# A change to a kernel

A Trainium2 kernel in raw Bass. Each change is traced through the code before it is run; then its result is given, and at the end why.

## The inputs

From the reference program:

~~~python
kernel_name = 'mk_conv_attn_hybrid_d2_conv_nhwc768_r4_7e7bc7'
~~~

The reference program's inputs, by name, type and shape:

~~~text
x: float32 [8, 32, 32, 192]
L0_conv_qkv_w: float32 [192, 576]
L0_conv_qkv_b: float32 [576]
L0_conv_proj_w: float32 [192, 192]
L0_conv_proj_b: float32 [192]
L0_conv_rel_pos_h: float32 [63, 16]
L0_conv_rel_pos_w: float32 [63, 16]
L1_attn_Wq: float32 [192, 192]
L1_attn_bq: float32 [192]
L1_attn_Wk: float32 [192, 192]
L1_attn_bk: float32 [192]
L1_attn_Wv: float32 [192, 192]
L1_attn_bv: float32 [192]
L1_ffn_W1: float32 [16, 192, 192]
L1_ffn_b1: float32 [16, 192]
L1_ffn_W2: float32 [16, 192, 192]
L1_ffn_b2: float32 [16, 192]
L1_ffn_Wg: float32 [16, 192]
L1_ffn_bg: float32 [16]
~~~

## The kernel

This version passes the check below. Parts that the changes do not touch are left out, as marked.

~~~python
from contextlib import ExitStack
import concourse.bass as bass
import numpy as np
from concourse import mybir
F32 = mybir.dt.float32
F16 = mybir.dt.float16
I32 = mybir.dt.int32
ALU = mybir.AluOpType
ACT = mybir.ActivationFunctionType
AX = mybir.AxisListType
P = 128
B, HI, WI, C = 8, 32, 32, 192
L = HI * WI
T = B * L
NH, HD = 12, 16
GH = 4
NG = NH // GH
STEPS = B * NG
CC = C // 2
KT = L // P
QH = L // 512
VW = 2 * HD
REL = HI + WI
PAIR = 2 * L
ROUNDS = T // PAIR
NCH = 3
GROUPS = 32
MAXSCALE = 64.0
E_N = 16
def make_identity(nc, pool, ident, done):
    nc.gpsimd.memset(ident[:, :], 0.0).then_inc(done, 1)
    pool.wait_ge(done, 1)
    nc.gpsimd.affine_select(out=ident[:, :], in_=ident[:, :], compare_op=ALU.not_equal, fill=1.0,
                            base=0, pattern=[[-1, P]], channel_multiplier=1).then_inc(done, 1)
def attention(nc, name, rel, scale, QK, RL, RLH, VN, OD, onehot_dram, head, early=None):
    QR = (3 if rel else 4) * HD
    R = QR + (2 * WI if rel else 0)
    RH = R + 1
    KR = RH + (8 if rel else 0)
    NA = 2 if rel else 1
    MR = 64
    BLK = QH * KT
    UNITS = GH * KT
    HALVES = 2 * UNITS
    PER_BLK = HALVES // BLK
    MAXBLK = BLK - 3
    EARLY = PER_BLK * (BLK - MAXBLK)
    ITERS = STEPS // 2
    with ExitStack() as ctx:
        def sb(n, shape, dt):
            return ctx.enter_context(nc.sbuf_tensor(f"{name}_{n}", shape, dt))
        def sem(n):
            return ctx.enter_context(nc.semaphore(f"{name}_{n}"))
# ... lines 54 to 61 left out
        KM = [head.KM, sb("kmax1", [P, 2, L], F16)]
        V = [sb(f"v{i}", [P, KT, GH, VW], F32) for i in range(2)]
        PT = sb("probs", [P, 2, GH, 512], F32)
        MX = [head.MX, sb("halfmax1", [P, UNITS, 2], F32)]
        MC, MT, ident = head.MC, head.MT, head.ident
        OT = sb("outT", [P, QH, 512], F32)
        RC = sb("recip", [P, 4 * GH, 1], F32)
        OS = sb("out", [P, QH, 4 * GH, HD], F32)
        psS = ctx.enter_context(nc.psum_tensor(f"{name}_psS", [P, 4, 512], F32))
        psR = ctx.enter_context(nc.psum_tensor(f"{name}_psR", [P, 3, 512], F32))
        psO = ctx.enter_context(nc.psum_tensor(f"{name}_psO", [P, 512], F32))
        const_done = sem("const_done")
        const_dma = sem("const_dma")
        const_km = [head.const_km, sem("const_km1")]
        loaded = [sem(f"loaded{i}") for i in range(2)]
        loadedm = [head.loadedm, sem("loadedm1")]
        relrow = [sem(f"relrow{c}") for c in range(2)]
        mrow = sem("mrow")
        scores = sem("scores")
        exped = sem("exped")
        pvdone = sem("pvdone")
        ring_full = sem("ring_full")
        ring_free = sem("ring_free")
        maxed = sem("maxed")
        otc = sem("otc")
        recips = sem("recips")
        paced = sem("paced")
        stored = [sem(f"stored{i}") for i in range(QH)]
        TERMS = ((0, 0), (0, 1), (1, 0)) if rel else ((0, 0), (0, 1), (1, 0), (1, 1))
        NLOAD = ((NA + 1) * 3 + NA * 3 + 2) if rel else 2 * 4 + 2
        NLOADM = 2 * (2 + 2 + 3) if rel else 2 * 2 * 4
        NROW = NA
        CONSTS = 16 * 2 * (11 if rel else 1)
        NREL = 6
        SCORES, PVS, HALFS = 2 * BLK, BLK, QH
        def jobs_of(u, first, last):
            after = [[] for _ in range(BLK + 1)]
            for blk in range(BLK):
                offset, j = (1, EARLY + PER_BLK * blk) if blk < MAXBLK else (2, PER_BLK * (blk - MAXBLK))
                if not (last and u + offset >= 2):
                    after[blk] += [("max", j + i, offset) for i in range(PER_BLK)]
            if not (last and u == 1):
                after[MAXBLK].insert(2, ("rows",))
            after[KT + 2].append(("back", 0, 0))
            if not (first and u == 0):
                after[2].append(("back", -1, 1))
            if last and u == 1:
                after[BLK].append(("back", 0, 1))
            return after
        FIRST = [("max", j, 0) for j in range(HALVES)] + [("rows",)] + [("max", j, 1) for j in range(EARLY)]
        PROLOGUE = len(FIRST)
        def number(first, last):
            at, out = 0, []
            for u in range(2):
                after = []
                for js in jobs_of(u, first, last):
                    after.append([(at + n, j) for n, j in enumerate(js)])
                    at += len(js)
                out.append(after)
            return out, at
        JOBS_FIRST, N_FIRST = number(True, False)
        JOBS, N_BODY = number(False, False)
        JOBS_LAST, _ = number(False, True)
        BASE0 = PROLOGUE
        BASE1 = PROLOGUE + N_FIRST
        def base_of(i):
            return BASE1 + (i - 1) * N_BODY
# ... lines 129 to 140 left out
        def max_of(j):
            r, half, p, qt = j % 2, j // 2 % 2, j // 4 % 2, j // 8
            return r, half, p, qt, r * 16 + p * 8 + qt
        block = ctx.enter_context(nc.Block())
# ... lines 145 to 163 left out
            def load_values(s, buf, part):
                x = slice(KT // 2 * part, KT // 2 * part + KT // 2)
                pool.dma_start(V[buf][:, x, :, :], VN[s][:, x, :, :]).then_inc(loaded[buf], 16)
# ... lines 167 to 207 left out
            def step(s, u, last):
                for blk in range(BLK):
                    pool.wait_ge(pvdone, s * PVS + blk + 2)
                    nc.gpsimd.sem_inc(paced, 1)
                    if not last:
                        load_maxima(s + 2, u, blk)
                    load(s + 1, 1 - u, blk)
# ... lines 215 to 220 left out
            def row_of_maxima(buf, free):
                sp.wait_ge(ring_free, free)
                for c in range(NA):
                    sp.dma_start(A[buf][c][R:R + 1, :, :].rearrange("o h (t q) -> o (h t) q", q=P), MT[:, :])\
                      .then_inc(mrow, 16)
# ... lines 226 to 231 left out
            def store(s, qh, base, n):
                sp.wait_ge(ring_free, base + n + 4)
                sp.dma_start(OD[s][:, 4 * qh:4 * qh + 4, :],
                             OS[:, qh, :, :].rearrange("p (t h) d -> p t (h d)", t=4)).then_inc(stored[qh], 16)
# ... lines 236 to 294 left out
        def _(pe):
            def job(jn, j, base, slot, free, buf, halves, rows):
                pe.wait_ge(ring_free, base + free)
                if j[0] == "max":
                    r, half, p, qt, _ = max_of(j[1])
                    b = (buf + j[2]) % 2
                    at = slice(64 * r, 64 * r + MR)
                    mm = nc.tensor.matmul(psR[:, slot, :], AM[b][half][at, p, P * qt:P * qt + P],
                                          KM[b][at, p, 512 * half:512 * half + 512], start=True, stop=True)
                elif j[0] == "rows":
                    pe.wait_ge(maxed, rows + 1)
                    mm = nc.tensor.transpose(psR[0:UNITS, slot, 0:P], MC[:, :], ident[:, :])
                else:
                    pe.wait_ge(otc, halves + QH * j[1] + j[2] + 2)
                    for qt in range(4):
                        mm = nc.tensor.transpose(psR[:, slot, P * qt:P * qt + P],
                                                 OT[:, j[2], P * qt:P * qt + P], ident[:, :])
                mm.then_inc(ring_full, 1)
            def scores_pair(buf, kt, qh, pair, n, pairs):
                pe.wait_ge(exped, pairs + n + 1)
                for j in range(2):
                    keys, queries = slice(P * kt, P * kt + P), slice(512 * qh, 512 * qh + 512)
                    h = 2 * pair + j
                    mm = nc.tensor.matmul(psS[:, (2 * n + j) % 4, :], K[buf][:, h, keys], A[buf][kt % NA][:, h, queries],
                                          start=True, stop=True)
                mm.then_inc(scores, 1)
            def pv(buf, blk, blks, halves):
                kt, qh = blk % KT, blk // KT
                pe.wait_ge(exped, 2 * (blks + blk + 1) + 2)
                if kt == 0:
                    pe.wait_ge(otc, halves + qh + 1)
                for h in range(GH):
                    mm = nc.tensor.matmul(psO[32 * h:32 * h + 32, :], V[buf][:, kt, h, :], PT[:, blk % 2, h, :],
                                          start=(kt == 0), stop=(kt == KT - 1))
                mm.then_inc(pvdone, 1)
            def step(i, u, jobs, base, first, last, slot, free):
                s = 2 * i + u
                blks, halves = s * BLK, s * QH
                pe.wait_ge(mrow, s * (16 * NROW) + 16 * NROW)
                pe.wait_ge(loaded[u], i * (16 * NLOAD) + 16 * NLOAD)
                for blk in range(BLK):
                    kt, qh = blk % KT, blk // KT
# ... lines 337 to 377 left out
        def _(act):
            head.wait_projected(act)
            nc.scalar.sem_inc(exped, 2)
            nc.scalar.sem_inc(otc, 1)
            def copy_out(s, qh, before):
                act.wait_ge(pvdone, s * PVS + KT * (qh + 1) + 2)
                if before is not None:
                    act.wait_ge(ring_free, before + 4)
                nc.scalar.copy(OT[:, qh, :], psO[:, :]).then_inc(otc, 1)
            def step(i, u, first, last, before):
                s = 2 * i + u
                for n in range(2 * BLK):
                    blk, pair = n // 2, n % 2
                    act.wait_ge(scores, s * SCORES + n + 1)
                    act.wait_ge(pvdone, s * PVS + blk + 1)
                    b0 = 2 * n % 4
                    nc.scalar.activation(PT[:, blk % 2, 2 * pair:2 * pair + 2, :], psS[:, b0:b0 + 2, :], ACT.Exp,
                                         scale=scale).then_inc(exped, 1)
                    if n == 1 and not (first and u == 0):
                        copy_out(s - 1, 1, before(u - 1, 1))
                    if n == 2 * KT + 1:
                        copy_out(s, 0, before(u, 0))
                if last and u == 1:
                    copy_out(s, 1, before(u, 1))
            def before_first(u, qh):
                if u == 0:
                    return None
                return BASE0 + back_number(JOBS_FIRST, 0, 0, 0) if qh == 0 else BASE0 + back_number(JOBS_FIRST, 1, -1, 1)
            def before_in(base, prior, prior_jobs, jobs):
                def f(u, qh):
                    if qh == 0:
                        return base + back_number(jobs, 0, 0, 0) if u == 1 else prior + back_number(prior_jobs, 1, 0, 0)
                    if u == -1:
                        return prior + back_number(prior_jobs, 1, -1, 1)
                    return base + back_number(jobs, u, -1, 1)
                return f
            for u in range(2):
                step(0, u, True, False, before_first)
            step_1 = before_in(base_of(1), BASE0, JOBS_FIRST, JOBS)
# ... lines 417 to 425 left out
        def _(dve):
            nc.vector.sem_inc(pvdone, 2)
            nc.vector.sem_inc(ring_free, 3)
            def job(jn, j, base, slot, buf, steps):
                dve.wait_ge(ring_full, base + jn + 1)
                if j[0] == "max":
                    r, half, p, qt, unit = max_of(j[1])
                    mx = MX[(buf + j[2]) % 2]
                    nc.vector.tensor_reduce(mx[:, unit, half:half + 1], psR[:, slot, :], AX.X, ALU.max)\
                        .then_inc(ring_free, 1)
                    if j[1] == HALVES - 1:
                        dve.wait_ge(ring_free, base + jn + 4)
                        nc.vector.tensor_tensor(MC[:, :], mx[:, :, 0], mx[:, :, 1], ALU.max).then_inc(maxed, 1)
                elif j[0] == "rows":
                    if steps is not None:
                        dve.wait_ge(mrow, steps * (16 * NROW) + 16 * NROW)
                    nc.vector.tensor_scalar(MT[:, :], psR[0:UNITS, slot, 0:P], -1.0 / MAXSCALE, None, ALU.mult)\
                        .then_inc(ring_free, 1)
                else:
                    qh, half = j[2], steps * QH + j[1] * QH + j[2]
                    o = psR[:, slot, :].rearrange("p (x v) -> p x v", v=VW)
                    dve.wait_ge(ring_free, base + jn + 3)
                    nc.vector.reciprocal(RC[:, :, :], o[:, :, HD:HD + 1]).then_inc(recips, 1)
                    dve.wait_ge(recips, half + 1)
                    dve.wait_ge(stored[qh], steps * 16 + (16 * j[1] + 16))
                    nc.vector.tensor_tensor(OS[:, qh, :, :], o[:, :, 0:HD], RC[:, :, :].to_broadcast([P, 4 * GH, HD]),
                                            ALU.mult).then_inc(ring_free, 1)
            for n, j in enumerate(FIRST):
                job(n, j, 0, first_slot(n), 0, None)
            def step(i, u, jobs, base, slot):
                for js in jobs[u]:
                    for jn, j in js:
                        job(jn, j, base, slot(jn), u, 2 * i + u)
            for u in range(2):
                step(0, u, JOBS_FIRST, BASE0, lambda n: first_slot(BASE0 + n))
            with dve.Fori(1, ITERS - 1) as i:
                for u in range(2):
# ... lines 463 to 468 stand in the diff
    RX = 8
    EPS = 1e-5
    with ExitStack() as ctx:
        def sb(n, shape, dt=F32):
            return ctx.enter_context(nc.sbuf_tensor(f"{name}_{n}", shape, dt))
        def ps(n, shape):
            return ctx.enter_context(nc.psum_tensor(f"{name}_{n}", shape, F32))
        def sem(n):
            return ctx.enter_context(nc.semaphore(f"{name}_{n}"))
        def stored():
            return [sb(f"half{i}", [P, NCH, PAIR], F16) for i in range(2)], sb("v", [P, NT, NH, VW])
        if not first:
            HL, VT = stored()
            X = sb("x", [P, NT, C])
        XN = sb("xnT", [CC, 2, PAIR])
        QF = sb("qk", [P, NCH, PAIR])
        if first:
            X = sb("xT", [CC, 2, PAIR])
        else:
            O = sb("attn", [P, NT, C])
            XM = sb("xm", [P, NT, C])
        WQK = sb("wqk", [CC, 2, 2 * C])
        WV = sb("wv", [CC, 2, C])
        BV2 = sb("bv", [P, 2 * C])
        if first:
            RT = sb("relT", [P, 2, 2 * HI - 1, GH])
            RTS = [sb(f"relThalf{i}", [P, 2, 2 * HI - 1, GH], F16) for i in range(2)]
# ... lines 496 to 498 left out
        SC = sb("sc", [P, NCH])
        psQ = ps("psQ", [P, 2, 512])
        psV = ps("psV", [P, 2, 512])
        psR = ps("psR", [P, 4, 512])
        PROJ = [psV[:, 0, :], psV[:, 1, :], psR[:, 0, :], psR[:, 1, :]]
# ... lines 504 to 517 left out
        if first:
# ... lines 519 to 525 left out
            HALF = sb("half", [CC, 4])
# ... lines 527 to 531 left out
            XS = range(0, HI, RX)
            BANKS = ([(g, hw, x0, 64 * g) for hw in range(2) for x0 in XS for g in range(2)] +
# ... lines 534 to 542 left out
        else:
            OTs = sb("attnT", [CC, 2, 2, P])
            WP = sb("wproj", [CC, 2, C])
# ... lines 546 to 549 left out
            HALF = sb("half", [P, NT])
            RS = sb("rstd", [P, NT])
            ident = sb("ident", [P, P])
# ... lines 553 to 596 left out
        block = ctx.enter_context(nc.Block())
        @block.sync
        def _(sp):
# ... lines 600 to 608 left out
            if first:
                sp.dma_start(G[:, :], CONST["group"]).then_inc(wload, 16)
                sp.wait_ge(preset, 3)
                for r in range(2):
                    for h in range(GH):
                        for hw in range(2):
                            row = 64 * r + HD * h
# ... lines 616 to 854 left out
        def _(dve):
# ... lines 856 to 921 left out
            def low_half(j, m, tokens=slice(0, PAIR)):
                dve.wait_ge(hi, j * NCH + m + 1)
                dve.wait_ge(qkst, j * 192 + 16)
                half = nc.vector.scalar_tensor_tensor(HL[1][:, m, tokens], QF[:, m, tokens], SC[:, m:m + 1],
# ... lines 926 to 982 left out
CM = C + 2
EMPTY = 1 << 20
def route(nc, name, early, ON, WG, BG, X3, SLOTS, TR, IXA):
    NT = PAIR // P
    EPS = 1e-5
    with ExitStack() as ctx:
        def sb(n, shape, dt=F32):
            return ctx.enter_context(nc.sbuf_tensor(f"{name}_{n}", shape, dt))
        def ps(n, shape):
            return ctx.enter_context(nc.psum_tensor(f"{name}_{n}", shape, F32))
        def sem(n):
            return ctx.enter_context(nc.semaphore(f"{name}_{n}"))
        XR = early.X
        Os = [early.O, sb("attn", [P, 2, NG, KT, GH * HD])]
        XT = sb("xT", [CC, 2, PAIR])
# ... lines 998 to 1000 left out
        HALF = sb("half", [P, NT, 1])
# ... lines 1002 to 1013 left out
        PW = sb("place", [P, NT, E_N])
# ... lines 1015 to 1018 left out
        TRI = sb("before", [P, P])
        ONE = sb("ones", [P, P])
        ident = sb("ident", [P, P])
# ... lines 1022 to 1060 left out
        NM = 4
# ... lines 1062 to 1064 left out
        block = ctx.enter_context(nc.Block())
# ... lines 1066 to 1176 left out
        def _(act):
            for r in range(ROUNDS):
                for n in range(NT // 2):
                    act.wait_ge(xtp, r * (NT // 2) + (n + 1))
                    for t in range(2):
                        a = nc.scalar.copy(XT[:, :, P * (2 * n + t):P * (2 * n + t + 1)],
                                           psT[0:CC, n % 4, 2 * P * t:2 * P * t + 2 * P]
                                           .rearrange("p (c t) -> p c t", c=2))
                    a.then_inc(xts, 1)
        @block.vector
        def _(dve):
# ... lines 1188 to 1190 left out
            def normalise(r):
                X, at = XR[:, tiles(r), :], r * NM
                dve.wait_ge(oload[r % 2], r // 2 * 96 + 96)
                for b in range(2):
                    x = X[:, KT * b:KT * b + KT, 0:C].rearrange("p t (g c) -> p t g c", g=NG)
                    ins = nc.vector.tensor_tensor(x, x, Os[r % 2][:, b].rearrange("p g t c -> p t g c"), ALU.add)
# ... lines 1197 to 1258 left out
            def step(at, ins):
                ins.then_inc(fin, 1)
                dve.wait_ge(fin, at)
# ... lines 1262 to 1283 left out
def experts(nc, name, X3, W, wl, WDONE, TLs, IXA, OUT):
# ... lines 1285 to 1288 left out
    with ExitStack() as ctx:
        def sb(n, shape, dt=F32):
            return ctx.enter_context(nc.sbuf_tensor(f"{name}_{n}", shape, dt))
        def ps(n, shape):
            return ctx.enter_context(nc.psum_tensor(f"{name}_{n}", shape, F32))
        def sem(n):
            return ctx.enter_context(nc.semaphore(f"{name}_{n}"))
# ... lines 1296 to 1298 left out
        XM = sb("xm", [P, 2, C])
        XT = sb("xmT", [CC + 1, 2, 2, P])
# ... lines 1301 to 1303 left out
        ident = sb("ident", [P, P])
# ... lines 1305 to 1312 left out
        free = sem("free")
# ... lines 1314 to 1323 left out
        block = ctx.enter_context(nc.Block())
        @block.gpsimd
        def _(pool):
# ... lines 1327 to 1340 left out
            for i in range(1):
# ... lines 1342 to 1357 left out
                nc.gpsimd.sem_inc(gate, 1)
        @block.tensor
        def _(pe):
            pe.wait_ge(made, 5)
            pe.wait_ge(wl, WDONE)
            def turn(dst, src, done):
                for c in range(2):
                    mm = nc.tensor.transpose(dst[0:CC, P * c:P * c + P], src[:, CC * c:CC * c + CC], ident[:, :])
                mm.then_inc(done, 1)
            def layer(dst, xT, w, e, done):
                for c in range(2):
                    k = CC + c
                    mm = nc.tensor.matmul(dst[:, 0:C], xT[0:k, c, :], w[0:k, c, bass.ds(e, 1), :]
                                          .rearrange("p o n -> p (o n)"), start=(c == 0), stop=(c == 1))
                mm.then_inc(done, 1)
# ... lines 1373 to 1397 left out
        def _(act):
            nc.scalar.sem_inc(xts, 2)
            nc.scalar.sem_inc(hs, 2)
            nc.scalar.sem_inc(hts, 2)
            act.wait_ge(made, 5)
            def to_sbuf(dst, src, done):
                nc.scalar.copy(dst[0:CC], src[0:CC, 0:2 * P].rearrange("p (c t) -> p c t", c=2)).then_inc(done, 1)
# ... lines 1405 to 1417 left out
                        act.wait_ge(htp, n + (m + 1))
                        act.wait_ge(yp, n + (m + 1))
                        to_sbuf(HT[:, m % 2], psG[:, m % 2, :], hts)
        @block.vector
        def _(dve):
            nc.vector.sem_inc(xtp, 2)
            nc.vector.sem_inc(hp, 2)
            nc.vector.sem_inc(yp, 2)
            nc.vector.sem_inc(ys, 2)
            for i in range(1):
                n = i * UN
                for k in range(UN + 4):
                    if k < UN:
                        q, p = k % NB, k % 2
                        dve.wait_ge(got[q], i * (16 * UN // NB) + 16 * (k // NB + 1))
                        dve.wait_ge(xtp, n + (k + 1))
                        nc.vector.tensor_scalar(XM[:, p, :], XG[:, q, 0:C], XG[:, q, C:C + 1], XG[:, q, C + 1:CM],
                                                ALU.subtract, ALU.mult).then_inc(xm, 1)
                    if k >= 4:
                        m = k - 4
                        dve.wait_ge(yp, n + (m + 1 + 2))
                        dve.wait_ge(free, n + (m + 1))
                        nc.vector.tensor_tensor(Y[:, m % NB, :], psY[:, m % 2, 0:C], XG[:, m % NB, 0:C], ALU.add)\
                            .then_inc(ys, 1)
class Head:
    def __init__(self, nc, ctx, name, rel, QK, RL, RLH, onehot):
        def sb(n, shape, dt):
            return ctx.enter_context(nc.sbuf_tensor(f"{name}_{n}", shape, dt))
# ... lines 1446 to 1459 stand in the diff
        self.LAST = 96 + (192 if rel else 0)
    def wait_projected(self, engine):
        engine.wait_ge(self.qkst, ROUNDS * 192 + 16)
# ... lines 1463 to 1484 stand in the diff
            for half in range(2):
                cols = slice(512 * half, 512 * half + 512)
                pool.dma_start(KM[at + WI:64 * r + 64, :, cols], every(onehot[16 * half:16 * half + 16, cols], 2))\
                    .then_inc(self.const_km, 16)
        pool.wait_ge(self.xst, 384 + 16)
        for r in range(2):
            at = 64 * r
            pool.dma_start(KM[at:at + HD, :, :], pair(0, 1, r)).then_inc(self.loadedm, 16)
            for half in range(2):
                am = self.AM[half]
                pool.dma_start(am[at:at + HD, :, :], pair(0, 0, r)).then_inc(self.loadedm, 16)
                pool.dma_start(am[at + HD:at + HD + WI, :, :],
                               self.RL[0, 0].rearrange("(k r p) t -> r k p t", p=2, r=2)[r]).then_inc(self.loadedm, 16)
                pool.dma_start(am[at + HD + WI:at + 64, :, :],
                               self.RLH[0].rearrange("x i (k r p) t -> i r x k (p t)", p=2, r=2)
                               [0, r, 4 * half:4 * half + 4]).then_inc(self.loadedm, 16)
class Early:
    per = 6
    XDONE = 16 * (STEPS // 2 - 1)
    WDONE = 16 * 6
    def __init__(self, nc, ctx, X2, weights):
        self.X = ctx.enter_context(nc.sbuf_tensor("f_x", [P, T // P, CM], F32))
        self.W = [ctx.enter_context(nc.sbuf_tensor(f"f_w{i}", [CC + 1, 2, E_N, C], F32)) for i in (1, 2)]
        self.O = ctx.enter_context(nc.sbuf_tensor("f_attn", [P, 2, NG, KT, GH * HD], F32))
        self.xl = ctx.enter_context(nc.semaphore("f_xl"))
        self.ol = ctx.enter_context(nc.semaphore("f_ol"))
        self.wl = ctx.enter_context(nc.semaphore("f_wl"))
        self.X2, self.given = X2, weights
    def tokens(self, sp, t0, n):
        sp.dma_start(self.X[:, bass.ds(t0, n), 0:C],
                     self.X2[bass.ds(t0 * P, n * P), :].rearrange("(t p) c -> p t c", p=P)).then_inc(self.xl, 16)
    def attn(self, sp, OD, n):
        sp.dma_start(self.O[:, n // NG, n % NG, :, :], OD[n]).then_inc(self.ol, 16)
    def weights(self, sp, i, part):
        w, (wt, bias) = self.W[i], self.given[i]
        if part < 2:
            sp.dma_start(w[0:CC, part], wt.rearrange("(c p) e n -> c p e n", p=CC)[part]).then_inc(self.wl, 16)
        else:
            sp.dma_start(w[CC:CC + 1, 1], bias.rearrange("(o e) n -> o e n", o=1)).then_inc(self.wl, 16)
def hybrid_block(nc, a, out):
    def dram(n, shape, dt=F32):
        return nc.dram_tensor(n, shape, dt, kind=DRAM_KIND).ap()
    QK1 = dram("qk1", (STEPS, 2, 2, GH * HD, L), F16)
    RL1 = dram("rel1", (STEPS, 2, P, L), F16)
    RLH1 = dram("relh1", (STEPS, KT, 2, 4 * GH, L), F16)
    VN1 = dram("v1", (STEPS, P, KT, GH, VW))
    O1 = dram("attn1", (STEPS, P, KT, GH * HD))
    X2 = dram("x2", (T, C))
    QK2 = dram("qk2", (STEPS, 2, 2, GH * HD, L), F16)
    VN2 = dram("v2", (STEPS, P, KT, GH, VW))
    O2 = dram("attn2", (STEPS, P, KT, GH * HD))
    X3 = dram("x3", (T, CM))
    SLOTS = dram("slots", (LIST, 1), I32)
    const = {"group": a["group"], "sc": a["sc1"]}
    with ExitStack() as ctx:
        head = Head(nc, ctx, "h1", True, QK1, RL1, RLH1, a["onehot"])
        project(nc, "p1", True, a["xT"], {"wqk": a["c_wqk"], "bqk": a["c_bqk"], "wv": a["c_wv"], "bv": a["c_bv"],
                                          "relT": a["relT"]}, const, QK1, VN1, head, RL=RL1, RLH=RLH1)
        attention(nc, "a1", True, 1.0, QK1, RL1, RLH1, VN1, O1, a["onehot"], head)
    const = {"group": a["group"], "sc": a["sc2"]}
    with ExitStack() as ctx:
        head = Head(nc, ctx, "h2", False, QK2, None, None, a["onehot"])
        project(nc, "p2", False, a["x"], {"wqk": a["a_wqk"], "bqk": a["a_bqk"], "wv": a["a_wv"], "bv": a["a_bv"],
                                          "proj_w": a["proj_w"], "proj_b": a["proj_b"]}, const, QK2, VN2, head,
                ON=O1, X2=X2)
# ... lines 1550 to 1556 stand in the diff
def constants():
    t = np.arange(L)
    onehot = np.zeros((REL + 2, L), np.float16)
    onehot[t // WI, t] = 1
    onehot[HI + t % WI, t] = 1
    onehot[REL] = MAXSCALE
    c = np.arange(CC)
    n = C // GROUPS
    group = ((c[:, None] // n == c[None, :] // n) / n).astype(np.float32)
    rows = np.arange(NCH)[None, :] * P + np.arange(P)[:, None]
    sc1 = np.where(rows < C, 1.0, HD ** -0.5).astype(np.float32)
    return {"onehot": onehot, "group": group, "sc1": sc1, "sc2": np.ones((P, NCH), np.float32)}
def kernel(**inputs):
    import concourse.bacc as _bacc
    from concourse.bass_utils import run_bass_kernel_spmd as _run
    i = {k: np.asarray(v) for k, v in inputs.items()}
    x = i["x"].reshape(T, C)
    qkv_w, qkv_b = i["L0_conv_qkv_w"], i["L0_conv_qkv_b"]
    given = {
        "x": x, "xT": x.T,
        "c_wqk": qkv_w[:, :2 * C], "c_bqk": qkv_b[:2 * C], "c_wv": qkv_w[:, 2 * C:], "c_bv": qkv_b[2 * C:],
        "relT": np.stack([i["L0_conv_rel_pos_h"][::-1].T, i["L0_conv_rel_pos_w"][::-1].T]),
        "proj_w": i["L0_conv_proj_w"], "proj_b": i["L0_conv_proj_b"],
        "a_wqk": np.concatenate([i["L1_attn_Wq"], i["L1_attn_Wk"]], 1),
        "a_bqk": np.concatenate([i["L1_attn_bq"], i["L1_attn_bk"]]),
        "a_wv": i["L1_attn_Wv"], "a_bv": i["L1_attn_bv"],
        "wg": i["L1_ffn_Wg"].T, "bg": i["L1_ffn_bg"],
        "w1": i["L1_ffn_W1"].transpose(2, 0, 1), "b1": i["L1_ffn_b1"],
# ... lines 1585 to 1597 left out
~~~

## The check

Each version is built for the chip and then run in the instruction-level simulator with its race detector on. The run must end, and the outputs must be finite and agree with the reference within bounds. A version can fail by a data race, a semaphore race, a deadlock, NaN or inf, wrong values, a read of memory that it has not written, or a refusal by the build. The simulator fills memory that was never written with NaN and refuses most reads of bytes that still belong to an earlier tile.

## Change 1, to the kernel above

~~~diff
--- before.py
+++ after.py
@@ -463,6 +463,369 @@
                     step(i, u, JOBS, base_of(i), slot_of)
             for u in range(2):
                 step(ITERS - 1, u, JOBS_LAST, base_of(ITERS - 1), slot_of)
+def attention_pairs(nc, name, scale, QK, VN, OD, onehot_dram, head, early):
+    TERMS = ((0, 0), (0, 1), (1, 0))
+    R = len(TERMS) * HD
+    PAIRS = GH // 2
+    BLK = QH * KT
+    UNITS = GH * KT
+    HALF = PAIRS * 2 * KT // QH
+    PER_BLK = QH * HALF // BLK
+    NEXT = 5
+    AHEAD = NEXT + HALF // PER_BLK
+    EARLY = PER_BLK * (BLK - AHEAD)
+    RING = 2
+    BANKS = 3
+    ITERS = STEPS // 2
+    with ExitStack() as ctx:
+        def sb(n, shape, dt):
+            return ctx.enter_context(nc.sbuf_tensor(f"{name}_{n}", shape, dt))
+        def sem(n):
+            return ctx.enter_context(nc.semaphore(f"{name}_{n}"))
+        A = [head.A, sb("qrows1", [P, PAIRS, L], F16)]
+        K = [head.K, sb("krows1", [P, PAIRS, L], F16)]
+        V = [sb(f"v{i}", [P, KT, GH, VW], F32) for i in range(2)]
+        PT = sb("probs", [P, 2, GH, 512], F32)
+        MX = sb("halfmax", [P, UNITS, 2], F32)
+        MC = sb("rowmax", [P, UNITS], F32)
+        MT = sb("rowmaxT", [GH, QH, 512], F16)
+        ident = sb("ident", [P, P], F32)
+        OT = sb("outT", [P, QH, 512], F32)
+        RC = sb("recip", [P, 4 * GH, 1], F32)
+        OS = sb("out", [P, QH, 4 * GH, HD], F32)
+        psR = ctx.enter_context(nc.psum_tensor(f"{name}_psR", [P, RING, 1024], F32))
+        psS = ctx.enter_context(nc.psum_tensor(f"{name}_psS", [P, BANKS, 512], F32))
+        psO = ctx.enter_context(nc.psum_tensor(f"{name}_psO", [P, 512], F32))
+        const_done = sem("const_done")
+        const_dma = sem("const_dma")
+        loaded = [head.loaded, sem("loaded1")]
+        loadedv = [sem(f"loadedv{i}") for i in range(2)]
+        mrow = sem("mrow")
+        scores = sem("scores")
+        exped = sem("exped")
+        pvdone = sem("pvdone")
+        ring_full = sem("ring_full")
+        ring_free = sem("ring_free")
+        maxed = sem("maxed")
+        otc = sem("otc")
+        recips = sem("recips")
+        paced = sem("paced")
+        stored = [sem(f"stored{i}") for i in range(QH)]
+        NLOAD = 16 * 2 * 2 * len(TERMS)
+        NROW = 16 * 2
+        SCORES, PVS = GH * BLK + QH, BLK
+        assert SCORES % BANKS == 0
+        def jobs_of(u, first, last):
+            end = last and u == 1
+            out = [[] for _ in range(BLK + 1)]
+            for blk in range(BLK):
+                if blk < NEXT:
+                    offset, j = 0, HALF + EARLY + PER_BLK * blk
+                elif blk < AHEAD:
+                    offset, j = 1, PER_BLK * (blk - NEXT)
+                else:
+                    offset, j = 1, HALF + PER_BLK * (blk - AHEAD)
+                if not (end and offset):
+                    out[blk] += [("max", j + i, offset) for i in range(PER_BLK)]
+            if not (first and u == 0):
+                out[2].append(("back", -1, 1))
+            out[KT + 2].append(("back", 0, 0))
+            if end:
+                out[BLK].append(("back", 0, 1))
+            return out
+        PROLOGUE = HALF + EARLY
+        def number(first, last):
+            at, out = 0, []
+            for u in range(2):
+                step = []
+                for jobs in jobs_of(u, first, last):
+                    step.append([(at + n, j) for n, j in enumerate(jobs)])
+                    at += len(jobs)
+                out.append(step)
+            return out, at
+        JOBS_FIRST, N_FIRST = number(True, False)
+        JOBS, N_BODY = number(False, False)
+        JOBS_LAST, _ = number(False, True)
+        BASE0 = PROLOGUE
+        BASE1 = PROLOGUE + N_FIRST
+        assert N_BODY % RING == 0
+        def base_of(i):
+            return BASE1 + (i - 1) * N_BODY
+        def number_of(jobs, u, job):
+            return next(n for a in jobs[u] for n, j in a if j == job)
+        def max_of(j):
+            qh, t, pair, kh = j // HALF, j % HALF // (2 * PAIRS), j // 2 % PAIRS, j % 2
+            return qh, t, pair, kh, GH * (qh * (KT // QH) + t) + pair
+        def place(blk, o, end=False):
+            return GH * blk + o + (blk > NEXT) + (blk > AHEAD and not end)
+        def bank(m):
+            return (m + 1) % BANKS
+        block = ctx.enter_context(nc.Block())
+        @block.gpsimd
+        def _(pool):
+            def load_values(s, buf, part):
+                x = slice(KT // 2 * part, KT // 2 * part + KT // 2)
+                pool.dma_start(V[buf][:, x, :, :], VN[s][:, x, :, :]).then_inc(loadedv[buf], 16)
+            make_identity(nc, pool, ident, const_done)
+            head.load_step(pool, 1, A[1], K[1], loaded[1])
+            head.wait_projected(pool)
+            for part in range(2):
+                load_values(0, 0, part)
+            def step(s, u, first):
+                for blk in range(BLK):
+                    if blk == 0 and not first:
+                        pool.wait_ge(scores, s * SCORES + 1)
+                        nc.gpsimd.sem_inc(paced, 1)
+                        head.load_step(pool, s + 1, A[1 - u], K[1 - u], loaded[1 - u])
+                    if blk in (6, 8):
+                        pool.wait_ge(pvdone, s * PVS + blk + 2)
+                        nc.gpsimd.sem_inc(paced, 1)
+                        load_values(s + 1, 1 - u, blk // 2 - 3)
+            step(0, 0, True)
+            step(1, 1, False)
+            with pool.Fori(1, ITERS - 1) as i:
+                for u in range(2):
+                    step(2 * i + u, u, False)
+            step(STEPS - 2, 0, False)
+        @block.sync
+        def _(sp):
+            def row_of_maxima(buf, qh, unit):
+                sp.wait_ge(exped, unit + 1)
+                for r in range(2):
+                    row = 64 * r + R
+                    sp.dma_start(A[buf][row:row + 1, :, 512 * qh:512 * qh + 512], MT[PAIRS * r:PAIRS * r + PAIRS, qh, :])\
+                      .then_inc(mrow, 16)
+            def store(s, qh, base, n):
+                sp.wait_ge(ring_free, base + n + RING + 1)
+                sp.dma_start(OD[s][:, 4 * qh:4 * qh + 4, :],
+                             OS[:, qh, :, :].rearrange("p (t h) d -> p t (h d)", t=4)).then_inc(stored[qh], 16)
+            for qh in range(QH):
+                nc.sync.sem_inc(stored[qh], 16)
+            for i in range(2):
+                for r in range(2):
+                    row = 64 * r + R
+                    sp.dma_start(K[i][row:row + 1, :, :], onehot_dram[REL:REL + 1, :].rearrange("k (o t) -> k o t", o=1)
+                                 .to_broadcast([1, PAIRS, L])).then_inc(const_dma, 16)
+            head.wait_projected(sp)
+            row_of_maxima(0, 0, 0)
+            def step(i, u, jobs, base, first, last):
+                s = 2 * i + u
+                more = not (last and u == 1)
+                if u == 0 and not first:
+                    early.tokens(sp, (i - 1) * early.per, ROUNDS * PAIR // P - (ITERS - 2) * early.per if last else early.per)
+                for blk in range(BLK):
+                    if blk == NEXT + 1:
+                        row_of_maxima(u, 1, s * SCORES + place(NEXT, GH) + 1)
+                    if blk == AHEAD + 1 and more:
+                        row_of_maxima(1 - u, 0, s * SCORES + place(AHEAD, GH) + 1)
+                    if first and blk % 5 == 3:
+                        sp.wait_ge(pvdone, s * PVS + blk + 2)
+                        early.weights(sp, u, blk // 5)
+                    if last and u == 0 and blk == 6:
+                        for qh in range(QH):
+                            sp.wait_ge(stored[qh], 16 + 16 * 2 * NG)
+                    if last and u == 0 and blk in range(6, 12):
+                        sp.wait_ge(pvdone, s * PVS + blk + 2)
+                        early.attn(sp, OD, blk - 6)
+                    if blk == 4 and not (first and u == 0):
+                        store(s - 1, 1, base, number_of(jobs, u, ("back", -1, 1)))
+                    if blk == KT + 4:
+                        store(s, 0, base, number_of(jobs, u, ("back", 0, 0)))
+                if not more:
+                    store(s, 1, base, number_of(jobs, u, ("back", 0, 1)))
+            for u in range(2):
+                step(0, u, JOBS_FIRST, BASE0, True, False)
+            with sp.Fori(1, ITERS - 1) as i:
+                for u in range(2):
+                    step(i, u, JOBS, base_of(i), False, False)
+            for u in range(2):
+                step(ITERS - 1, u, JOBS_LAST, base_of(ITERS - 1), False, True)
+            for qh in range(QH):
+                sp.wait_ge(stored[qh], 16 * STEPS + 16)
+        @block.tensor
+        def _(pe):
+            def job(n, j, base, slot, buf, halves):
+                pe.wait_ge(ring_free, base + n + 1)
+                if j[0] == "max":
+                    qh, t, pair, kh, _ = max_of(j[1])
+                    b, q = (buf + j[2]) % 2, 512 * qh + P * t
+                    for r in range(2):
+                        of = slice(64 * r, 64 * r + R)
+                        mm = nc.tensor.matmul(psR[:, slot, 512 * r:512 * r + 512], A[b][of, pair, q:q + P],
+                                              K[b][of, pair, 512 * kh:512 * kh + 512], start=True, stop=True)
+                else:
+                    pe.wait_ge(otc, halves + QH * j[1] + j[2] + 2)
+                    for qt in range(4):
+                        mm = nc.tensor.transpose(psR[:, slot, P * qt:P * qt + P],
+                                                 OT[:, j[2], P * qt:P * qt + P], ident[:, :])
+                mm.then_inc(ring_full, 1)
+            def two_scores(s, buf, kt, qh, pair, m, first):
+                if not (first and m == 0):
+                    pe.wait_ge(exped, s * SCORES + m)
+                keys, queries = slice(P * kt, P * kt + P), slice(512 * qh, 512 * qh + 512)
+                for r in range(2):
+                    of = slice(64 * r, 64 * r + R + 1)
+                    nc.tensor.matmul(psS[:, bank(m + r), :], K[buf][of, pair, keys], A[buf][of, pair, queries],
+                                     start=True, stop=True).then_inc(scores, 1)
+            def row(half, m, combined, free):
+                pe.wait_ge(maxed, combined)
+                if free is not None:
+                    pe.wait_ge(exped, free)
+                for t in range(KT // QH):
+                    at = GH * (half * (KT // QH) + t)
+                    mm = nc.tensor.transpose(psS[0:GH, bank(m), P * t:P * t + P], MC[:, at:at + GH], ident[:, :])
+                mm.then_inc(scores, 1)
+            def pv(s, buf, i, blk, end=False):
+                kt, qh, halves = blk % KT, blk // KT, s * QH
+                pe.wait_ge(exped, s * SCORES + place(blk, GH - 1, end) + 2)
+                if blk == 0:
+                    pe.wait_ge(loadedv[buf], i * 32 + 32)
+                if kt == 0:
+                    pe.wait_ge(otc, halves + qh + 1)
+                for h in range(GH):
+                    mm = nc.tensor.matmul(psO[32 * h:32 * h + 32, :], V[buf][:, kt, h, :],
+                                          PT[:, blk % 2, 2 * (h % 2) + h // 2, :],
+                                          start=(kt == 0), stop=(kt == KT - 1))
+                mm.then_inc(pvdone, 1)
+            def step(i, u, jobs, base, first, last, shift):
+                s = 2 * i + u
+                end, start = last and u == 1, first and u == 0
+                pe.wait_ge(mrow, s * (QH * NROW) + NROW)
+                for blk in range(BLK):
+                    kt, qh = blk % KT, blk // KT
+                    if blk == NEXT and not end:
+                        pe.wait_ge(loaded[1 - u], i * NLOAD + (1 + u) * NLOAD)
+                    if blk == KT:
+                        pe.wait_ge(mrow, s * (QH * NROW) + QH * NROW)
+                    for pair in range(PAIRS):
+                        two_scores(s, u, kt, qh, pair, place(blk, 2 * pair, end), start)
+                        for n, j in jobs[u][blk][:1] if pair == 0 else jobs[u][blk][1:]:
+                            job(n, j, base, (n + shift) % RING, u, s * QH)
+                    if blk == NEXT:
+                        m = place(blk, GH)
+                        row(1, m, 2 * s + 2, s * SCORES + (m + 2 - BANKS))
+                    if blk == AHEAD and not end:
+                        m = place(blk, GH)
+                        row(0, m, 2 * s + 3, s * SCORES + (m + 2 - BANKS))
+                    if blk >= 1:
+                        pv(s, u, i, blk - 1, end)
+                    elif not start:
+                        pv(s - 1, 1 - u, i + u - 1, BLK - 1)
+                if end:
+                    pv(s, u, i, BLK - 1, end)
+                    for n, j in jobs[u][BLK]:
+                        job(n, j, base, (n + shift) % RING, u, s * QH)
+            pe.wait_ge(const_done, 2)
+            pe.wait_ge(loaded[0], NLOAD)
+            for n in range(PROLOGUE):
+                job(n, ("max", n, 0), 0, n % RING, 0, 0)
+                if n == HALF + 1:
+                    row(0, -1, 1, None)
+            pe.wait_ge(const_dma, 16 * 4)
+            for u in range(2):
+                step(0, u, JOBS_FIRST, BASE0, True, False, BASE0)
+            with pe.Fori(1, ITERS - 1) as i:
+                for u in range(2):
+                    step(i, u, JOBS, base_of(i), False, False, BASE1)
+            for u in range(2):
+                step(ITERS - 1, u, JOBS_LAST, base_of(ITERS - 1), False, True, BASE1)
+        @block.scalar
+        def _(act):
+            head.wait_projected(act)
+            nc.scalar.sem_inc(otc, 1)
+            def copy_out(s, qh, before):
+                act.wait_ge(pvdone, s * PVS + KT * (qh + 1) + 2)
+                if before is not None:
+                    act.wait_ge(ring_free, before + RING + 1)
+                nc.scalar.copy(OT[:, qh, :], psO[:, :]).then_inc(otc, 1)
+            def row(half, s, m, done):
+                act.wait_ge(scores, s * SCORES + m + 2)
+                if done is not None:
+                    act.wait_ge(mrow, done)
+                nc.scalar.activation(MT[:, half, :], psS[0:GH, bank(m), :], ACT.Copy, scale=-1.0 / MAXSCALE).then_inc(exped, 1)
+            def step(i, u, first, last, before):
+                s = 2 * i + u
+                end = last and u == 1
+                for blk in range(BLK):
+                    for o in range(GH):
+                        m = place(blk, o, end)
+                        act.wait_ge(scores, s * SCORES + m + 2)
+                        if o == 0:
+                            act.wait_ge(pvdone, s * PVS + blk + 1)
+                        nc.scalar.activation(PT[:, blk % 2, o, :], psS[:, bank(m), :], ACT.Exp, scale=scale)\
+                            .then_inc(exped, 1)
+                    if blk == NEXT:
+                        row(1, s, place(blk, GH), s * (QH * NROW) + NROW)
+                    if blk == AHEAD and not end:
+                        row(0, s, place(blk, GH), s * (QH * NROW) + 2 * NROW)
+                    if blk == 0 and not (first and u == 0):
+                        copy_out(s - 1, 1, before(u - 1, 1))
+                    if blk == KT:
+                        copy_out(s, 0, before(u, 0))
+                if end:
+                    copy_out(s, 1, before(u, 1))
+            def before_first(u, qh):
+                if u == 0:
+                    return None
+                return BASE0 + (number_of(JOBS_FIRST, 0, ("back", 0, 0)) if qh == 0 else
+                                number_of(JOBS_FIRST, 1, ("back", -1, 1)))
+            def before_in(base, prior, prior_jobs, jobs):
+                def f(u, qh):
+                    if qh == 0:
+                        return (base + number_of(jobs, 0, ("back", 0, 0)) if u == 1 else
+                                prior + number_of(prior_jobs, 1, ("back", 0, 0)))
+                    if u == -1:
+                        return prior + number_of(prior_jobs, 1, ("back", -1, 1))
+                    return base + number_of(jobs, u, ("back", -1, 1))
+                return f
+            row(0, 0, -1, None)
+            for u in range(2):
+                step(0, u, True, False, before_first)
+            step_1 = before_in(base_of(1), BASE0, JOBS_FIRST, JOBS)
+            for u in range(2):
+                step(1, u, False, False, step_1)
+            with act.Fori(2, ITERS - 1) as i:
+                for u in range(2):
+                    step(i, u, False, False, before_in(base_of(i), base_of(i - 1), JOBS, JOBS))
+            for u in range(2):
+                step(ITERS - 1, u, False, True,
+                     before_in(base_of(ITERS - 1), base_of(ITERS - 2), JOBS, JOBS_LAST))
+        @block.vector
+        def _(dve):
+            nc.vector.sem_inc(pvdone, 2)
+            nc.vector.sem_inc(ring_free, RING)
+            def job(n, j, base, slot, s):
+                dve.wait_ge(ring_full, base + n + 1)
+                if j[0] == "max":
+                    qh, _, _, kh, unit = max_of(j[1])
+                    nc.vector.tensor_reduce(MX[:, unit:unit + GH - 1:PAIRS, kh], psR[:, slot, :].rearrange("p (r k) -> p r k", r=2),
+                                            AX.X, ALU.max).then_inc(ring_free, 1)
+                    if j[1] % HALF == HALF - 1:
+                        dve.wait_ge(ring_free, base + n + RING + 1)
+                        of = slice(UNITS // QH * qh, UNITS // QH * qh + UNITS // QH)
+                        nc.vector.tensor_tensor(MC[:, of], MX[:, of, 0], MX[:, of, 1], ALU.max).then_inc(maxed, 1)
+                else:
+                    qh, half = j[2], s * QH + j[1] * QH + j[2]
+                    o = psR[:, slot, 0:512].rearrange("p (x v) -> p x v", v=VW)
+                    dve.wait_ge(ring_free, base + n + RING)
+                    nc.vector.reciprocal(RC[:, :, :], o[:, :, HD:HD + 1]).then_inc(recips, 1)
+                    dve.wait_ge(recips, half + 1)
+                    dve.wait_ge(stored[qh], s * 16 + (16 * j[1] + 16))
+                    nc.vector.tensor_tensor(OS[:, qh, :, :], o[:, :, 0:HD], RC[:, :, :].to_broadcast([P, 4 * GH, HD]),
+                                            ALU.mult).then_inc(ring_free, 1)
+            for n in range(PROLOGUE):
+                job(n, ("max", n, 0), 0, n % RING, None)
+            def step(i, u, jobs, base, shift):
+                for blk in jobs[u]:
+                    for n, j in blk:
+                        job(n, j, base, (n + shift) % RING, 2 * i + u)
+            for u in range(2):
+                step(0, u, JOBS_FIRST, BASE0, BASE0)
+            with dve.Fori(1, ITERS - 1) as i:
+                for u in range(2):
+                    step(i, u, JOBS, base_of(i), BASE1)
+            for u in range(2):
+                step(ITERS - 1, u, JOBS_LAST, base_of(ITERS - 1), BASE1)
 def project(nc, name, first, IN, W, CONST, QK, VN, head, RL=None, RLH=None, ON=None, X2=None):
     NT = PAIR // P
     assert NCH == 3
@@ -1446,14 +1809,19 @@
         def sem(n):
             return ctx.enter_context(nc.semaphore(f"{name}_{n}"))
         self.rel, self.QK, self.RL, self.RLH, self.onehot = rel, QK, RL, RLH, onehot
-        self.AM = [sb(f"qmax0_{h}", [P, 2, L], F16) for h in range(2)] if rel else [sb("qmax0", [P, 2, L], F16)] * 2
-        self.KM = sb("kmax0", [P, 2, L], F16)
-        self.MX = sb("halfmax0", [P, GH * KT, 2], F32)
-        self.MC = sb("rowmax", [P, GH * KT], F32)
-        self.MT = sb("rowmaxT", [GH * KT, P], F16)
-        self.ident = sb("ident", [P, P], F32)
-        self.loadedm = sem("loadedm0")
-        self.const_km = sem("const_km0")
+        if rel:
+            self.AM = [sb(f"qmax0_{h}", [P, 2, L], F16) for h in range(2)]
+            self.KM = sb("kmax0", [P, 2, L], F16)
+            self.MX = sb("halfmax0", [P, GH * KT, 2], F32)
+            self.MC = sb("rowmax", [P, GH * KT], F32)
+            self.MT = sb("rowmaxT", [GH * KT, P], F16)
+            self.ident = sb("ident", [P, P], F32)
+            self.loadedm = sem("loadedm0")
+            self.const_km = sem("const_km0")
+        else:
+            self.A = sb("qrows0", [P, 2, L], F16)
+            self.K = sb("krows0", [P, 2, L], F16)
+            self.loaded = sem("loaded0")
         self.qkst, self.vst, self.xst = sem("qkst"), sem("vst"), sem("xst")
         self.last = sem("last")
         self.XST = ROUNDS * 384 - 192 + 16 if rel else ROUNDS * 64 + 16
@@ -1463,22 +1831,24 @@
         engine.wait_ge(self.vst, (ROUNDS - 1) * 96 + 16)
         engine.wait_ge(self.xst, self.XST)
         engine.wait_ge(self.last, self.LAST)
+    def load_step(self, pool, s, A, K, done):
+        for n, (a, k) in enumerate(((0, 0), (0, 1), (1, 0))):
+            for r in range(2):
+                of = slice(64 * r + HD * n, 64 * r + HD * n + HD)
+                pool.dma_start(A[of, :, :], self.QK[s, a, 0].rearrange("(r p d) t -> r d p t", p=2, r=2)[r]).then_inc(done, 16)
+                pool.dma_start(K[of, :, :], self.QK[s, k, 1].rearrange("(r p d) t -> r d p t", p=2, r=2)[r]).then_inc(done, 16)
     def load(self, pool):
         def pair(part, kind, r):
             return self.QK[0, part, kind].rearrange("(r p d) t -> r d p t", p=2, r=2)[r]
         def every(rows, n):
             k, t = rows.shape
             return rows.rearrange("k (o t) -> k o t", o=1).to_broadcast([k, n, t])
-        KM, onehot = self.KM, self.onehot
         pool.wait_ge(self.qkst, 192 + 16)
         pool.wait_ge(self.vst, 96 + 16)
         if not self.rel:
-            for n, (a, k) in enumerate(((0, 0), (0, 1), (1, 0), (1, 1))):
-                for r in range(2):
-                    of = slice(64 * r + HD * n, 64 * r + HD * n + HD)
-                    pool.dma_start(self.AM[0][of, :, :], pair(a, 0, r)).then_inc(self.loadedm, 16)
-                    pool.dma_start(KM[of, :, :], pair(k, 1, r)).then_inc(self.loadedm, 16)
+            self.load_step(pool, 0, self.A, self.K, self.loaded)
             return
+        KM, onehot = self.KM, self.onehot
         for r in range(2):
             at = 64 * r + HD
             pool.dma_start(KM[at:at + WI, :, :], every(onehot[HI:REL, :], 2)).then_inc(self.const_km, 16)
@@ -1550,7 +1920,7 @@
         early = Early(nc, ctx, X2, ((a["w1"], a["b1"]), (a["w2"], a["b2"])))
         TR = ctx.enter_context(nc.sbuf_tensor("f_tileExpert", [1, P], I32))
         IXA = ctx.enter_context(nc.sbuf_tensor("f_slotsAll", [P, NTILE], I32))
-        attention(nc, "a2", False, 1.0 / float(np.sqrt(C)), QK2, None, None, VN2, O2, a["onehot"], head, early)
+        attention_pairs(nc, "a2", 1.0 / float(np.sqrt(C)), QK2, VN2, O2, a["onehot"], head, early)
         route(nc, "r", early, O2, a["wg"], a["bg"], X3, SLOTS, TR, IXA)
         experts(nc, "e", X3, early.W, early.wl, early.WDONE, TR, IXA, out)
 DRAM_KIND = "Internal"
~~~

### Trace

1. The diff, in order.
 - New `attention_pairs`: A/K as two buffers [128,2,1024] fp16; V, PT, MX, MC, MT, ident, OT, RC, OS in its own SBUF; PSUM psR 4 banks, psS 3, psO 1.
 - New job list, numbering, `place` and `bank`.
 - Pool: identity, `load_step`, `load_values`.
 - SP: K row 48, `row_of_maxima`, stores, early loads.
 - PE: max jobs, two scores, row transposes, pv. ACT: exp, MT rows, copy-out. DVE: reduce, combine, back.
 - `Head`: the non-rel case keeps only A, K and `loaded`; `load_step` replaces the four-term load.
 - Call site: `attention_pairs` for a2.

2. Constants: BLK 16, HALF 16, PER_BLK 2, NEXT 5, AHEAD 13, EARLY 6, PROLOGUE 22, SCORES 66, NLOAD 12·16 = 192, NROW 32. PSUM is 4+3+1 = 8 banks, which fits exactly.

3. Jobs. Blocks 0–4 take j = 22..31 of this step, 5–12 take j = 0..15 of the next, 13–15 take 16..21 of the next. Each step has 32 max and 2 back jobs. N_FIRST = 67, BASE1 = 89, N_BODY = 68. Job 22+n in steps 0 and 1 uses (n+22)%2, and the body uses (n+89)%2 with an even base step, so the slot is always the global number mod 2.

4. Ring. PE waits `ring_free, base + n + 1`. With 2 given at the start, job N needs N−1 frees, so job N−2 has left the slot. The DVE combine waits base+n+3, its own reduce included; back waits base+n+2, all before it. These agree.

5. Does `place` skip an index? Block 5 gives 20..23 and its row 24; block 6 starts at 25. Block 13 gives 53..56 and its row 57; block 14 starts at 58; block 15 ends at 65. The end step drops 57 and ends at 64. The prologue row is −1. Counts after index m are s·66+m+2 on both `scores` and `exped`.

6. Banks: (m+1)%3, and 66 is divisible by 3. Writing m needs m−3 read, i.e. `exped` ≥ s·66+m−1; `two_scores` writes m and m+1 after s·66+m, which is exactly m+1's need. `row` waits s·66+m−1. In the first trip m=0,1 use banks 1,2, unused so far; m=2,3 wait for 2. The pair sits in row tiles 0 and 64 but in two banks, and a max job's two matmuls also take two banks, as the Trainium skill's PSUM page requires for different row tiles.

7. PT. ACT waits pvdone s·16+blk+1, which with the initial 2 means pv blk−2 is done. pv waits index `place(blk,3)`. PT is laid out as 2·pair+r; with head h = 2r+pair, pv's `2 * (h % 2) + h // 2` matches. The deferred pv 15 of step s−1 uses buffer 1−u and the unshifted `place`, right because only the final step is shortened.

8. Row of maxima. Reduce writes units unit and unit+2, for r=0,1; unit = 4·(4qh+t)+pair. The transpose puts 2r+pair on MT's partition, and the DMA takes MT[2r:2r+2]. Top slice 29:32:2 gives two elements. `maxed` runs 1, then 2s+2 (block 4), 2s+3 (block 12), as `row` asks. MC is rewritten only after DVE has waited on `ring_full` of jobs PE issued behind the reading transposes.

9. `mrow`: 32 at first, 64s+64 after half 1, 64s+96 after the next half 0. PE waits 64s+32 and at block 8 64s+64. ACT rewrites MT half 1 after 64s+32, half 0 after 64s+64; both cover the DMA that read it. No later row DMA can fill an earlier count, since its issue needs later `exped`. The destination [1,2,512] against [2,512] has the same extra leading one as the earlier [1,32,128] against [32,128].

10. Reload of A/K. Pool waits `scores, s * SCORES + 1`, which is index 65 of step s−1. The last max jobs on that buffer were in blocks 0–4 of s−1, and matmuls complete in order. `load_step` writes rows 0–47 and 64–111, leaving rows 48 and 112. PE waits `loaded` at block 5: 192 on buffer 1, then 384 on buffer 0, matching. V: 32 per load, reloaded from block 6 on, after pv 15 of s−1.

11. Copy-out. otc starts at 1. pv kt=0 waits 2s+qh+1. Back(−1,1) waits 2s+1, and its copy comes after ACT's block 0, with pv 15 issued in PE's block 0. `before` for step 2 names job back(−1,1) in `JOBS_FIRST[1]`. Nothing is circular: SP's block 6 and block 14 row DMAs precede PE's waits at block 8 and the next block 0. Early loads count 6 weights, 11 token DMAs (60+4 tiles) and 6 attn.

12. Now the start. `load_step(pool, 1, …)`, the identity memset, K's constant rows and DVE's MX/MC writes stand before or without `wait_projected`, and those buffers are no longer in `Head`. Do they overlay a pending project DMA? `Head`'s load on this same queue waited `qkst` 208, so QK of round 0 (steps 0–5) is in DRAM. For SBUF, Early takes about 111,104 bytes first. In project, HL, VT and X lie at 0–61,440 and XN, QF to 102,400, if addresses are reused from the bottom. A[1], K[1] then fall on attn and xm, around 111–120 KB, and MX, ident near 144 KB.

13. The pending stores are of HL, VT and a residual, which land under Early, provided X2 leaves from X. XM's name elsewhere (`experts`) is a normalised scratch copy, but project's store lines are left out. Whether the end of a `Block` orders the engines is also not printed; DVE in the old code likewise wrote with no `wait_projected`. This remains open, and no printed line makes it a fault.

14. Legality: reduce reads two PSUM banks in one AP, the MT activation goes to SBUF fp16, operands start at 0/64, pv outputs at 32h, all allowed. Dropping the low·low term loses about 2^-22, well inside float tolerance.

15. Weighing: every counter, slot and bank agrees. The riskiest access is the early write of A[1]/K[1] before `head.wait_projected(pool)`; the layout puts it on scratch rather than on the pending store sources. The forecast is a pass, with a data race there as the main alternative.

Verdict before the run: it passes the check (chance of passing: 66 in 100).

### Result

The version passed the check. It also gave the right result on a Trainium2 chip.

## Why change 1 passed

A near version failed with a data race:

~~~text
PsumBankConflict: PSUM bank conflict (core 0): DVE READ(a2_psR) and the earlier PE WRITE(a2_psR) both use PSUM bank 2, partitions 0-31, and nothing orders them: the earlier instruction is PE instruction #8147 and engine DVE is only synchronized with PE instructions through #8144.
Prior Instruction I-10524 :  PE Matmult wait:S[a2_ring_free]>=44 out=[dt.float32@a2_psR_set+1024:[[2048, 128], [1, 512]]] in=[dt.float16@a2_krows1_set+1536:[[2048, 48], [1, 512]], dt.float16@a2_qrows1_set+1280:[[2048, 48], [1, 128]]] start_tensor_calc=True stop_tensor_calc=True tile_size=(64, 128) tile_position=(0, 0) 
[cut]
~~~

From that version to this one (the hunks that bear on the fault; 4 others are left out):

~~~diff
--- before.py
+++ after.py
@@ -699,6 +699,6 @@
                         pe.wait_ge(mrow, s * (QH * NROW) + QH * NROW)
                     for pair in range(PAIRS):
-                        two_scores(s, u, kt, qh, pair, place(blk, 2 * pair), start)
-                        for n, j in jobs[u][blk][pair::PAIRS]:
+                        two_scores(s, u, kt, qh, pair, place(blk, 2 * pair, end), start)
+                        for n, j in jobs[u][blk][:1] if pair == 0 else jobs[u][blk][1:]:
                             job(n, j, base, (n + shift) % RING, u, s * QH)
                     if blk == NEXT:
~~~

It could most easily have broken where PE issues a block's jobs. `ring_full` is a bare count, and DVE reads job n after `ring_full, base + n + 1`, so PE must issue jobs in number order. Blocks with three jobs, such as 10 (`KT + 2`), have max, max, back. The passing line `jobs[u][blk][:1] if pair == 0 else jobs[u][blk][1:]` issues first, second, third.

The near version's `jobs[u][blk][pair::PAIRS]` gave pair 0 the first and third. The message fits step 0, block 10. `wait:S[a2_ring_free]>=44` gives n = 21 on base 22, global job 43, slot 1, bank 2. `krows1` +1536 and `qrows1` +1280 give pair 1, kh 1, t 2, so j = 11. The back job, n = 22, had already made `ring_full` 44, and DVE's wait for n = 21 passed on it. Two score matmuls then separate #8144, likely the last transpose of back, from #8147. The DVE read is likely the reduce of n = 21. The rule on the bank comes from the message and the PSUM page; the count rule comes from the code.

The hunk also adds `end` to the call of `place`. The old `place` is not printed; without `and not end` it would leave index 57 empty in the final step. By the code, ACT would then wait for `scores` 61 while PE waits for `exped` 60 past the step base: a deadlock, not run. `and not end` closes it.

The trace in hindsight. The forecast was right. Step 5 recounted the shortened final step, 61 to 64 in block 15, and so covered the fault inferred for the near version's `place`. The one that the message reports was never tested: steps 3 and 4 settle slot and wait counts but not that PE issues a block's jobs in number order, and step 15's "every counter, slot and bank agrees" leaves that out.

Step 3 is false in "Each step has 32 max and 2 back jobs": step 0 has 32 max and 1 back, which is why `N_FIRST` is 67, and the final step has 10 max and 3 back.

Step 12 is also false in saying that the early-written buffers are no longer in `Head`: `K[0]`, which gets constant rows before `wait_projected`, is `head.K`.

Steps 12 and 13 rest on guessed addresses and left-out store lines. The result settles that doubt for the simulator's detector; the chip run shows only a right result.

To carry over. When one count signals numbered jobs, list the order in which the producer issues them for every group size, above all where a slice splits a group between two places. Recount the indices in a final step that drops an item.
